# A change to a kernel

A Trainium2 kernel in Tile for eight cores. Each change is traced through the code before it is run; then its result is given, and at the end why.

## The inputs

From the reference program:

~~~python
kernel_name = 'mk_prb_d1_jaxref_r2_6b548a'
_drawn_inputs = setup_float32
def setup_float32(seed: int=0):
    np.random.seed(seed)
    _w = jnp.asarray
    def _L0_attn_setup():
        import jax, jax.numpy as jnp
        import numpy as np
        N, B, C = (144, 64, 512)
        H = 16
        P_PER_TASK = 4
        NUM_TASKS = 7
        def _prompt_mask(n, p, num_tasks, dtype):
            P = (num_tasks + 1) * p
            r = jnp.arange(n)[:, None]
            c = jnp.arange(n)[None, :]
            blocked = (c < P) & ~((r < P) & (r >= c // p * p))
            return jnp.where(blocked, -jnp.inf, 0.0).astype(dtype)
        key = jax.random.key(0)
        k1, k2, k3 = jax.random.split(key, 3)
        x = jax.random.normal(k1, (N, B, C), dtype=jnp.float32)
        Wqkv = jax.random.normal(k2, (3 * C, C), dtype=jnp.float32) * 0.02
        bqkv = jnp.zeros((3 * C,), dtype=jnp.float32)
        Wproj = jax.random.normal(k3, (C, C), dtype=jnp.float32) * 0.02
        bproj = jnp.zeros((C,), dtype=jnp.float32)
        return {'x': x, 'Wqkv': Wqkv, 'bqkv': bqkv, 'Wproj': Wproj, 'bproj': bproj}
    _L0_attn_in = _L0_attn_setup()
    def _L0_ffn_setup():
        import jax, jax.numpy as jnp
        import numpy as np
        FP8_MAX = 448.0
        SCALE = 1.0
        _FP8_DTYPE = getattr(jnp, 'float8_e4m3fn', jnp.float16)
        def quantize_e4m3(t, scale):
            return jnp.clip(t / scale, -FP8_MAX, FP8_MAX).astype(_FP8_DTYPE)
        key = jax.random.key(0)
        kx, kw = jax.random.split(key)
        B, N, C, F = (8, 2048, 512, 512)
        x = jax.random.normal(kx, (B, N, C), dtype=jnp.float32)
        weight = jax.random.normal(kw, (F, C), dtype=jnp.float32) * 0.02
        bias = jnp.zeros((F,), dtype=jnp.float32)
        return {'x': x, 'weight': weight, 'bias': bias}
    _L0_ffn_in = _L0_ffn_setup()
    _d = {'L0_attn_x': _L0_attn_in['x'], 'L0_attn_Wqkv': _L0_attn_in['Wqkv'], 'L0_attn_bqkv': _L0_attn_in['bqkv'], 'L0_attn_Wproj': _L0_attn_in['Wproj'], 'L0_attn_bproj': _L0_attn_in['bproj'], 'L0_ffn_weight': _L0_ffn_in['weight'], 'L0_ffn_bias': _L0_ffn_in['bias']}
    _x0 = _d['L0_attn_x']
    _d['L0_attn_x'] = jax.random.normal(jax.random.fold_in(jax.random.key(0), 1), (8, 2048, 512), dtype=_x0.dtype)
    del _x0
    return _d
def setup_float32(seed=0):
    import zlib
    import numpy as np
    out = dict(_drawn_inputs(seed))
    spreads = {'L0_attn_bqkv': (0.0, 0.1), 'L0_attn_bproj': (0.0, 0.1), 'L0_ffn_bias': (0.0, 0.1)}
    factors = {}
    for name, (base, spread) in spreads.items():
        noise = np.random.default_rng([zlib.crc32(name.encode()), seed]).standard_normal(out[name].shape)
        drawn = base * np.exp(spread * noise) if base else spread * noise
        out[name] = jnp.asarray(drawn.astype(out[name].dtype))
    for name, factor in factors.items():
        out[name] = (out[name] * factor).astype(out[name].dtype)
    return out
def setup_inputs():
    return {k: jnp.asarray(v).astype(jnp.bfloat16) for k, v in setup_float32(0).items()}
~~~

## The kernel

This version passes the check below.

~~~python
import ml_dtypes
import numpy as np
from concourse import bass, libnrt, mybir
from concourse.libnrt import PhysicalAddress
BF = mybir.dt.bfloat16
F32 = mybir.dt.float32
I16 = mybir.dt.int16
POOL = mybir.EngineType.Pool
SP = mybir.EngineType.SP
PE = mybir.EngineType.PE
ACTE = mybir.EngineType.Activation
DVE = mybir.EngineType.DVE
ACT = mybir.ActivationFunctionType
ALU = mybir.AluOpType
AX = mybir.AxisListType
NTOK = 8
SIZES = [1] + [2] * 6 + [1] * 3
STARTS = [sum(SIZES[:u]) for u in range(len(SIZES))]
UNITS = len(SIZES)
GMAX = max(SIZES)
HALF = [(0, 64), (64, 128)]
COLS = [(0, 256), (256, 512)]
FULL = [(0, 128)]
LAST = UNITS - 1
SB = 4
EPS = 1e-5
SCALE = 32 ** -0.5
MAGIC = 1.5 * 2.0**20
CHUNKS = {u: [(u, g, p) for g in range(SIZES[u]) for p in (HALF if u >= UNITS - 2 else FULL)] for u in range(SB, UNITS)}
SEMS = {c: SB + i for i, c in enumerate(c for u in range(SB, UNITS) for c in CHUNKS[u])}
def input_shard_spec():
    return {}
def _mask():
    r = np.arange(NTOK)[:, None]
    c = np.arange(NTOK)[None, :]
    blocked = (c < 32) & ~((r < 32) & (r >= c // 4 * 4))
    m = np.full((32, 32), -1e30, np.float32)
    for b in range(4):
        m[b * 8 : b * 8 + 8, b * 8 : b * 8 + 8] = np.where(blocked, -1e30, 0.0)
    return np.tile(m, (4, GMAX * 4))
def kernel(tc, ins, outs):
    nc = tc.nc
    x, out = ins["L0_attn_x"], outs[0]
    bufs = [nc.dram_tensor(f"recv{u}", [8, 16 * SIZES[u], 8, 512], BF, kind="Internal") for u in range(SB)]
    ident_d = nc.inline_tensor(np.eye(128, dtype=np.float32).astype(ml_dtypes.bfloat16))
    ident4_d = nc.inline_tensor(np.tile(np.eye(32, dtype=np.float32), (4, 4)).astype(ml_dtypes.bfloat16))
    mask_d = nc.inline_tensor(_mask().astype(ml_dtypes.bfloat16))
    pid = nc.sync.partition_id()
    xr = x.rearrange("n (b r) c -> r b n c", r=8)
    outr = out.rearrange("n (b r) c -> b n (r c)", r=8)
    with (
        tc.sbuf_pool(name="const", bufs=1) as cp,
        tc.sbuf_pool(name="xin", bufs=1) as xp,
        tc.sbuf_pool(name="work", bufs=2) as wp,
        tc.psum_pool(name="big", bufs=1) as pbig,
        tc.psum_pool(name="mm", bufs=4) as pmm,
    ):
        recv = {u: xp.tile([128, SIZES[u], 8, 512], BF, name=f"recv{u}") for u in range(SB, UNITS)}
        with (
            tc.collective(
                replica_groups=[list(range(8))], shared_outs=[b[:] for b in bufs] + [r[:] for r in recv.values()], sems=SB + len(SEMS)
            ) as cc,
            tc.manual_schedule(engines={PE, ACTE, DVE, POOL}),
        ):
            body(tc, nc, ins, out, cc, bufs, recv, pid, xr, outr, ident_d, ident4_d, mask_d, cp, xp, wp, pbig, pmm)
def body(tc, nc, ins, out, cc, bufs, recv, pid, xr, outr, ident_d, ident4_d, mask_d, cp, xp, wp, pbig, pmm):
    if True:
        xts = {}
        big = pbig.tile([128, 4, 512], F32, name="big")
        def load_x(u, eng):
            t = xp.tile([128, SIZES[u], 512], BF, name=f"x{u}")
            for g in range(SIZES[u]):
                b0 = (STARTS[u] + g) * 16
                eng.dma_start(out=t[:, g, :], in_=xr[bass.ds(pid, 1), b0 : b0 + 16].rearrange("r b n c -> (r b) n c"))
            xts[u] = t
        ident = cp.tile([128, 128], BF, name="ident")
        nc.scalar.dma_start(out=ident[:], in_=ident_d[:])
        def load_w(tag, shape, dt, nbufs, src):
            halves = []
            for h in range(2):
                t = wp.tile(shape, dt, name=tag, bufs=nbufs)
                t = t[:] if len(shape) == 2 else t[:].rearrange("p a b -> p (a b)")
                t = (t.bitcast(BF) if dt != BF else t).rearrange("p (t c) -> p t c", t=2)
                nc.sync.dma_start(out=t, in_=src[256 * h : 256 * h + 256, :].rearrange("(t p) c -> p t c", p=128))
                halves.append(t)
            return halves
        load_x(0, nc.sync)
        wqk = []
        for h in range(4):
            t = wp.tile([128, 2, 512], BF, name="v", bufs=4)
            (nc.scalar if h == 0 else nc.sync).dma_start(
                out=t[:], in_=ins["L0_attn_Wqkv"][256 * h : 256 * h + 256, :].rearrange("(t p) c -> p t c", p=128)
            )
            wqk.append(t)
        nc.scalar.preload_act_table_set("natural_log_exp_and_others")
        bqkv = ins["L0_attn_bqkv"]
        bq = cp.tile([128, 4], BF, name="bq")
        nc.sync.dma_start(out=bq[:], in_=bqkv[0:512].rearrange("(t p) -> p t", p=128))
        load_x(1, nc.sync)
        wv = load_w("xqT", [128, 4, 256], BF, 4, ins["L0_attn_Wqkv"][1024:1536, :])
        ident4 = cp.tile([128, 128], BF, name="ident4")
        nc.sync.dma_start(out=ident4[:], in_=ident4_d[:])
        maskb = cp.tile([128, 32 * GMAX * 4], BF, name="maskb")
        nc.sync.dma_start(out=maskb[:], in_=mask_d[:])
        wpj = load_w("oT", [128, 1024], BF, 2, ins["L0_attn_Wproj"])
        load_x(2, nc.sync)
        bv = cp.tile([128, 4], BF, name="bv")
        nc.sync.dma_start(out=bv[:], in_=bqkv[1024:1536].rearrange("(t p) -> p t", p=128))
        brow = cp.tile([1, 2, 512], BF, name="brow")
        nc.sync.dma_start(out=brow[:, 0, :], in_=ins["L0_attn_bproj"].rearrange("(o c) -> o c", o=1))
        nc.sync.dma_start(out=brow[:, 1, :], in_=ins["L0_ffn_bias"].rearrange("(o c) -> o c", o=1))
        wf = load_w("xb", [128, 512], F32, 5, ins["L0_ffn_weight"])
        for u in range(3, UNITS):
            load_x(u, nc.sync)
        warm = cp.tile([128, 512], BF, name="warm")
        nc.vector.memset(warm[:], 0.0)
        epst = cp.tile([128, 1], F32, name="epst")
        nc.vector.memset(epst[:], EPS)
        ones = cp.tile([1, 128], BF, name="ones")
        nc.vector.memset(ones[:], 1.0)
        def quant_head(src, n, tag="q"):
            cl = wp.tile([128, n], BF, name=f"{tag}_cl")
            nc.vector.tensor_scalar(cl[:], src, 448.0, -448.0, op0=ALU.min, op1=ALU.max)
            ex = wp.tile([128, n], BF, name=f"{tag}_ex", bufs=1)
            nc.vector.tensor_scalar(
                ex[:].bitcast(I16), cl[:].bitcast(I16), 0x7F80, None, op0=ALU.bitwise_and
            )
            mg = wp.tile([128, n], BF, name=f"{tag}_mg")
            nc.vector.tensor_scalar(mg[:], ex[:], 2.0**-6, MAGIC, op0=ALU.max, op1=ALU.mult)
            return cl, mg
        def quant_tail(dst, cl, mg, n, eng, tag="q"):
            sm = wp.tile([128, n], F32, name=f"{tag}_sm", bufs=1)
            eng.tensor_tensor(sm[:], cl[:], mg[:], op=ALU.add)
            eng.tensor_tensor(dst, sm[:], mg[:], op=ALU.subtract)
        xnTs, xqTs, qTs, kTs, vs, pts, oTs, ots, xbs, mvs, rss, xns, qh, ss, ds, ps_, os_ = ({} for _ in range(17))
        def stats(u, gs=None):
            G = SIZES[u]
            if u not in mvs:
                mvs[u] = wp.tile([128, G, 2], F32, name="mv")
            st = wp.tile([128, G, 6], F32, name="st")
            gs = range(G) if gs is None else gs
            for g in gs:
                nc.vector.bn_stats(st[:, g, :], xts[u][:, g, :])
            for g in gs:
                nc.vector.bn_aggr(mvs[u][:, g, :], st[:, g, :])
        def rstd(u, g0=0, g1=None):
            if u not in rss:
                rss[u] = wp.tile([128, SIZES[u]], F32, name="rs")
            rs = rss[u][:, g0 : g1 or SIZES[u]]
            nc.scalar.activation(rs, mvs[u][:, g0 : g1 or SIZES[u], 1], ACT.Ln, bias=epst[:])
            nc.scalar.activation(rs, rs, ACT.Exp, scale=-0.5)
        def norm(u):
            G = SIZES[u]
            xn = wp.tile([128, G, 512], BF, name="xn")
            for g in range(G):
                nc.vector.tensor_scalar(
                    xn[:, g, :], xts[u][:, g, :], mvs[u][:, g, 0:1], rss[u][:, g : g + 1],
                    op0=ALU.subtract, op1=ALU.mult,
                )
            xns[u] = xn
        def transp(u, evacs=None):
            G = SIZES[u]
            xnT = wp.tile([128, 4, G * 128], BF, name="xnT")
            gsets = [[g] for g in range(G)] if evacs else [range(G)]
            for n, gs in enumerate(gsets):
                t0, W = gs[0] * 128, len(gs) * 128
                ps = pmm.tile([128, 4, W], BF, name="mm")
                for g in gs:
                    for kc in range(4):
                        nc.tensor.transpose(
                            ps[:, kc, g * 128 - t0 : g * 128 - t0 + 128],
                            xns[u][:, g, kc * 128 : kc * 128 + 128],
                            ident[:],
                        )
                (evacs[n] if evacs else nc.scalar.copy)(xnT[:, :, t0 : t0 + W], ps[:])
            xnTs[u] = xnT
        def xquant_head(u):
            qh[u] = quant_head(xnTs[u][:].rearrange("p k t -> p (k t)"), SIZES[u] * 512)
        def xquant_tail(u):
            xqT = wp.tile([128, 4, SIZES[u] * 128], BF, name="xqT", bufs=4)
            quant_tail(xqT[:].rearrange("p k t -> p (k t)"), *qh[u], SIZES[u] * 512, nc.gpsimd)
            xqTs[u] = xqT
        def qk_mm(u, ct):
            G = SIZES[u]
            ps = pmm.tile([128, 2, G * 128], F32, name="mm")
            for c2 in range(2):
                for kc in range(4):
                    nc.tensor.matmul(
                        ps[:, c2, :], wqkT[:, kc, (ct + c2) * 128 : (ct + c2) * 128 + 128], xnTs[u][:, kc, :],
                        start=kc == 0, stop=kc == 3,
                    )
            return ps
        def qproj(u, halves=(0, 1)):
            if u not in qTs:
                qTs[u] = wp.tile([128, 4, SIZES[u] * 128], BF, name="qT")
            for half in halves:
                ps = qk_mm(u, half * 2)
                for c2 in range(2):
                    ct = half * 2 + c2
                    nc.scalar.activation(qTs[u][:, ct, :], ps[:, c2, :], ACT.Identity, bias=bqf[:, ct : ct + 1])
        def kproj(u, evacs=None):
            kT = wp.tile([128, 4, SIZES[u] * 128], BF, name="kT")
            for half in range(2):
                ps = qk_mm(u, 4 + half * 2)
                (evacs[half] if evacs else nc.scalar.copy)(kT[:, half * 2 : half * 2 + 2, :], ps[:])
            kTs[u] = kT
        def vproj(u, gs=None):
            G = SIZES[u]
            if u not in vs:
                vs[u] = wp.tile([128, G, 512], BF, name="v", bufs=4)
            for g in range(G) if gs is None else gs:
                ps = pmm.tile([128, 512], F32, name="mm")
                for kc in range(4):
                    nc.tensor.matmul(
                        ps[:], xnTs[u][:, kc, g * 128 : g * 128 + 128], wvT[:, kc, :], start=kc == 0, stop=kc == 3
                    )
                nc.scalar.copy(vs[u][:, g, :], ps[:])
        def scores(u, gs=None):
            G = SIZES[u]
            qT, kT = qTs[u], kTs[u]
            X = G * 4
            gs = range(G) if gs is None else gs
            if 0 in gs:
                for i in range(4):
                    nc.tensor.matmul(
                        big[:, i, 0 : X * 32],
                        ident4[32 * i : 32 * i + 32, :],
                        maskb[32 * i : 32 * i + 32, 0 : X * 32],
                        start=True, stop=False, tile_position=(32 * i, 0), skip_group_check=True,
                    )
            for g in gs:
                for ct in range(4):
                    o = (g * 4 + ct) * 32
                    for i in range(4):
                        for j in range(4):
                            t0 = g * 128 + 32 * j
                            nc.tensor.matmul(
                                big[32 * j : 32 * j + 32, i, o : o + 32],
                                qT[32 * i : 32 * i + 32, ct, t0 : t0 + 32],
                                kT[32 * i : 32 * i + 32, ct, t0 : t0 + 32],
                                start=False, stop=True, tile_position=(32 * i, 32 * j), skip_group_check=True,
                            )
            ss[u] = big[:, :, 0 : X * 32].rearrange("p i (x k) -> p i x k", k=32)
        def smax(u):
            X = SIZES[u] * 4
            mx = wp.tile([128, 4, X], F32, name="mx")
            nc.vector.reduce_max(mx[:], ss[u], axis=AX.X)
            d = wp.tile([128, 4, X, 32], F32, name="d", bufs=1)
            nc.vector.tensor_tensor(d[:], ss[u], mx[:].unsqueeze(3).to_broadcast([128, 4, X, 32]), op=ALU.subtract)
            ds[u] = d
        def sexp(u):
            p = wp.tile([128, 4, SIZES[u] * 4, 32], BF, name="p", bufs=1)
            nc.scalar.activation(p[:], ds[u][:], ACT.Exp, scale=SCALE)
            ps_[u] = p
        def snorm(u):
            X = SIZES[u] * 4
            p = ps_[u]
            z = wp.tile([128, 4, X], F32, name="z")
            nc.vector.reduce_sum(z[:], p[:], axis=AX.X)
            nc.vector.reciprocal(z[:], z[:])
            pn = wp.tile([128, 4, X, 32], BF, name="pn", bufs=1)
            nc.vector.tensor_tensor(pn[:], p[:], z[:].unsqueeze(3).to_broadcast([128, 4, X, 32]), op=ALU.mult)
            pt = wp.tile([128, 4 * X * 32], BF, name="pt", bufs=2)
            nc.vector.transpose(pt[:], pn[:].rearrange("p i x k -> p (i x k)"))
            pts[u] = pt
        def av(u, gs=None):
            G = SIZES[u]
            pt = pts[u][:].rearrange("p (i x k) -> p i x k", i=4, k=32)
            v = vs[u]
            gs = range(G) if gs is None else gs
            for g in gs:
                for ct in range(4):
                    xo = g * 4 + ct
                    for i in range(4):
                        h = ct * 4 + i
                        for j in range(4):
                            nc.tensor.matmul(
                                big[32 * i : 32 * i + 32, j, 256 + xo * 32 : 256 + xo * 32 + 32],
                                v[32 * j : 32 * j + 32, g, h * 32 : h * 32 + 32],
                                pt[32 * j : 32 * j + 32, i, xo, :],
                                start=True, stop=True, tile_position=(32 * j, 32 * i), skip_group_check=True,
                            )
            if gs[-1] != G - 1:
                return
            oT = wp.tile([128, 1024], BF, name="oT")
            oTs[u] = oT[:, 0 : G * 512].rearrange("p (c g j q) -> p c g j q", c=4, g=G, j=4)
            for g in range(G):
                nc.scalar.copy(
                    oTs[u][:, :, g, :, :].rearrange("p c j q -> p j c q"),
                    big[:, :, 256 + g * 128 : 384 + g * 128].rearrange("p j (c q) -> p j c q", c=4),
                )
        def xbias(u):
            for g in range(SIZES[u]):
                xb = wp.tile([128, 512], F32, name="xb", bufs=5)
                nc.gpsimd.tensor_tensor(xb[:], xts[u][:, g, :], bias[:], op=ALU.add)
                xbs[u, g] = xb
        pss = {}
        def ffn(u, gs=None):
            for g in range(SIZES[u]) if gs is None else gs:
                ps = pmm.tile([128, 512], F32, name="mm")
                for kc in range(4):
                    nc.tensor.matmul(
                        ps[:], xqTs[u][:, kc, g * 128 : g * 128 + 128], wfT[:, kc, :], start=kc == 0, stop=False
                    )
                pss[u, g] = ps
        def proj(u):
            G = SIZES[u]
            ot = recv[u][:, :, 0, :] if u >= SB else xp.tile([128, G, 512], BF, name=f"o{u}")
            for g in range(G):
                ps = pss[u, g]
                for ct in range(4):
                    nc.tensor.matmul(
                        ps[:], oTs[u][:, ct, g, :, :].rearrange("p j q -> p (j q)"), wpT[:, ct, :],
                        start=False, stop=ct == 3,
                    )
                nc.vector.tensor_tensor(ot[:, g, :], ps[:], xbs[u, g][:], op=ALU.add)
            ots[u] = ot
        def ffn_last():
            for h, (c0, c1) in enumerate(COLS):
                ps = pmm.tile([128, 256], F32, name="mm")
                for kc in range(4):
                    nc.tensor.matmul(ps[:], xqTs[LAST][:, kc, 0:128], wfT[:, kc, c0:c1], start=kc == 0, stop=False)
                pss[LAST, h] = ps
        def proj_last():
            ots[LAST] = recv[LAST][:, :, 0, :]
            for h, (c0, c1) in enumerate(COLS):
                ps = pss[LAST, h]
                for ct in range(4):
                    nc.tensor.matmul(
                        ps[:], oTs[LAST][:, ct, 0, :, :].rearrange("p j q -> p (j q)"), wpT[:, ct, c0:c1],
                        start=False, stop=ct == 3,
                    )
                nc.vector.tensor_tensor(ots[LAST][:, 0, c0:c1], ps[:], xbs[LAST, 0][:, c0:c1], op=ALU.add)
        def send(us):
            for arm in tc.SwitchCoreId([POOL, SP], n=128):
                me = arm.logical % 8
                base = arm.logical - me
                phys = [libnrt.logical_to_physical_core_id(base + r, arm.node_id_4) for r in range(8)]
                pa = PhysicalAddress.from_phys(phys[0], node_id=arm.node_id_4)
                tot = sum(libnrt.get_dma_mask_from_physical(phys[r], phys[0]).bit_count() for r in range(1, 8))
                if me == 0 and 0 in us:
                    cc.wait_entry_barrier(synchronizes=[b[:] for b in bufs] + [r[:] for r in recv.values()])
                mask = libnrt.get_dma_mask_from_physical(phys[me], phys[0])
                def move(dst, src, sem):
                    cc.remote_dma(
                        dst, src, remote_sem=cc.sems[sem], pid=pa.pnc, routing_id=pa.rid, dma_engine_mask=mask
                    )
                for u in us:
                    b0, G = STARTS[u] * 16, SIZES[u]
                    if me and u < SB:
                        move(bufs[u][:, :, me, :].rearrange("n (g b) c -> b n g c", g=G), ots[u][:], u)
                    elif me:
                        for c0, c1 in COLS if u == LAST else [(0, 512)]:
                            for c in CHUNKS[u]:
                                _, g, (p0, p1) = c
                                move(recv[u][p0:p1, g, me, c0:c1], recv[u][p0:p1, g, 0, c0:c1], SEMS[c])
                    elif u >= SB:
                        for c in CHUNKS[u]:
                            _, g, (p0, p1) = c
                            n = len(COLS) if u == LAST else 1
                            cc.wait_inc(cc.sems[SEMS[c]], tot * n, acquire=[recv[u][p0:p1, g, 1:, :]])
                            bg = b0 + g * 16
                            nc.sync.dma_start(
                                out=outr[bg + p0 // 8 : bg + p1 // 8],
                                in_=recv[u][p0:p1, g].rearrange("p r c -> p (r c)"),
                            )
                    else:
                        for g in range(G):
                            nc.sync.dma_start(
                                out=bufs[u][:, g * 16 : g * 16 + 16, 0, :].rearrange("n b c -> b n c"),
                                in_=ots[u][:, g, :],
                            )
                        cc.wait_inc(cc.sems[u], tot, acquire=[bufs[u][:, :, 1:, :]])
                        nc.sync.dma_start(
                            out=outr[b0 : b0 + G * 16].rearrange("(b e) n f -> b n e f", e=G),
                            in_=bufs[u][:].rearrange("n (b e) r c -> b n e (r c)", e=G),
                        )
        def wtrans(dst, src, o0, evac):
            ps = pmm.tile([128, 4, 256], BF, name="mm")
            for t in range(2):
                for kc in range(4):
                    nc.tensor.transpose(
                        ps[:, kc, t * 128 : t * 128 + 128], src[:, t, kc * 128 : kc * 128 + 128], ident[:]
                    )
            evac(dst[:, :, o0 : o0 + 256], ps[:])
        wqkT = cp.tile([128, 4, 1024], BF, name="wqkT")
        wvT = cp.tile([128, 4, 512], BF, name="wvT")
        wfT = cp.tile([128, 4, 512], BF, name="wfT")
        wpT = cp.tile([128, 4, 512], BF, name="wpT")
        vcopy, scopy = nc.vector.tensor_copy, nc.scalar.copy
        bqf = cp.tile([128, 4], F32, name="bqf")
        bias = cp.tile([128, 512], F32, name="bias")
        def quant_wf(h):
            w = wf[h].rearrange("p t c -> p (t c)")
            quant_tail(w, *quant_head(w, 1024), 1024, nc.gpsimd)
        def bvb_prep():
            bvb = cp.tile([128, 4, 128], BF, name="bvb")
            nc.vector.tensor_copy(bvb[:], bv[:].unsqueeze(2).to_broadcast([128, 4, 128]))
            return bvb
        def bias_prep(bvb):
            bps = pmm.tile([128, 512], F32, name="mm")
            for r in range(2):
                nc.tensor.matmul(bps[:], ones[:], brow[:, r, :], start=r == 0, stop=False)
            for kc in range(4):
                nc.tensor.matmul(bps[:], bvb[:, kc, :], wpT[:, kc, :], start=False, stop=kc == 3)
            nc.scalar.copy(bias[:], bps[:])
        def wffn_prep():
            wtrans(wfT, wf[0], 0, scopy)
            wtrans(wfT, wf[1], 256, scopy)
        def warm_up(n):
            for _ in range(n):
                nc.tensor.matmul(
                    big[:, 0, :], warm[:, 0:128], warm[:], start=True, stop=True, skip_group_check=True
                )
        stats(0)
        rstd(0)
        norm(0)
        warm_up(7)
        wtrans(wqkT, wqk[0], 0, scopy)
        warm_up(1)
        wtrans(wqkT, wqk[1], 256, vcopy)
        wtrans(wqkT, wqk[2], 512, scopy)
        transp(0, [vcopy])
        nc.vector.tensor_copy(bqf[:], bq[:])
        wtrans(wqkT, wqk[3], 768, scopy)
        stats(1)
        qproj(0, [0])
        rstd(1)
        qproj(0, [1])
        kproj(0, [vcopy, scopy])
        norm(1)
        wtrans(wvT, wv[0], 0, scopy)
        transp(1, [vcopy, scopy])
        scores(0)
        wtrans(wvT, wv[1], 256, scopy)
        smax(0)
        xquant_head(0)
        xquant_tail(0)
        sexp(0)
        wtrans(wpT, wpj[0], 0, vcopy)
        qproj(1, [0])
        wtrans(wpT, wpj[1], 256, vcopy)
        stats(2)
        qproj(1, [1])
        rstd(2)
        norm(2)
        snorm(0)
        kproj(1)
        bvb = bvb_prep()
        quant_wf(0)
        vproj(0)
        transp(2)
        quant_wf(1)
        vproj(1)
        bias_prep(bvb)
        xquant_head(1)
        xquant_tail(1)
        stats(3)
        xquant_head(2)
        rstd(3)
        for u in range(1, 7):
            two = SIZES[u - 1] == 2
            scores(u, [0])
            qproj(u + 1)
            scores(u, [1])
            if u == 6:
                norm(8)
                norm(9)
            smax(u)
            kproj(u + 1)
            sexp(u)
            if u == 1:
                wffn_prep()
            if u < 6:
                norm(u + 2)
                stats(u + 3)
            if u == 5:
                stats(9)
            snorm(u)
            if u >= 2:
                send([u - 2])
            xquant_tail(u + 1)
            xbias(u - 1)
            vproj(u + 1, [0])
            if SIZES[u + 1] == 2:
                av(u - 1, [0])
                vproj(u + 1, [1])
                transp(u + 2)
            else:
                transp(8)
                av(u - 1, [0])
                transp(9)
            if u < 6:
                xquant_head(u + 2)
            if u < 6:
                rstd(u + 3)
            if u == 5:
                rstd(9)
            ffn(u - 1, [0])
            if two:
                av(u - 1, [1])
                ffn(u - 1, [1])
            proj(u - 1)
        scores(7)
        smax(7)
        xquant_head(8)
        xquant_head(9)
        qproj(8)
        sexp(7)
        kproj(8)
        snorm(7)
        send([5])
        xbias(6)
        xquant_tail(8)
        xquant_tail(9)
        xbias(7)
        xbias(8)
        xbias(9)
        av(6, [0])
        vproj(8)
        av(6, [1])
        ffn(6, [0])
        scores(8)
        smax(8)
        sexp(8)
        ffn(6, [1])
        proj(6)
        snorm(8)
        av(7)
        ffn(7)
        proj(7)
        qproj(9)
        kproj(9)
        scores(9)
        smax(9)
        sexp(9)
        ffn(8)
        av(8)
        vproj(9)
        snorm(9)
        proj(8)
        ffn_last()
        av(9)
        proj_last()
        send([6, 7, 8, 9])
~~~

## The check

Each version is built for the chip and then run in the instruction-level simulator with its race detector on. The run must end, and the outputs must be finite and agree with the reference within bounds. A version can fail by a data race, a semaphore race, a deadlock, NaN or inf, wrong values, a read of memory that it has not written, or a refusal by the build. The simulator fills memory that was never written with NaN and refuses most reads of bytes that still belong to an earlier tile. Tile gives a tile its slot at its first write; tiles of one tag take their slots in the order in which the code first writes them, while other ready work may be reordered; a deadlock over slots is found when the kernel is built. The race detector takes semaphore waits and drains, with what follows from them, as order. Queue order serves between TensorE's matmuls and transposes, except in the row-tile case below; on another engine it does not order a compute instruction's write after an earlier compute instruction's read, whatever the distance. It also counts as data races, when nothing orders them, two engines on one PSUM bank and 32-partition quadrant, reads included; two matmuls from different row tiles of one tiling mode into one bank and quadrant; and two Pool instructions in which different Q7 cores both read or both write the same 16 partitions, the cores being counted from each operand's start partition. A wait on an engine's compute instruction covers its earlier compute instructions. Most reads of SBUF or PSUM bytes last written under another tensor's name are refused, padding included.

## Change 1, to the kernel above

~~~diff
--- before.py
+++ after.py
@@ -102,14 +102,14 @@
         nc.sync.dma_start(out=ident4[:], in_=ident4_d[:])
         maskb = cp.tile([128, 32 * GMAX * 4], BF, name="maskb")
         nc.sync.dma_start(out=maskb[:], in_=mask_d[:])
+        wf = load_w("xb", [128, 512], F32, 5, ins["L0_ffn_weight"])
+        load_x(2, nc.sync)
         wpj = load_w("oT", [128, 1024], BF, 2, ins["L0_attn_Wproj"])
-        load_x(2, nc.sync)
         bv = cp.tile([128, 4], BF, name="bv")
         nc.sync.dma_start(out=bv[:], in_=bqkv[1024:1536].rearrange("(t p) -> p t", p=128))
         brow = cp.tile([1, 2, 512], BF, name="brow")
         nc.sync.dma_start(out=brow[:, 0, :], in_=ins["L0_attn_bproj"].rearrange("(o c) -> o c", o=1))
         nc.sync.dma_start(out=brow[:, 1, :], in_=ins["L0_ffn_bias"].rearrange("(o c) -> o c", o=1))
-        wf = load_w("xb", [128, 512], F32, 5, ins["L0_ffn_weight"])
         for u in range(3, UNITS):
             load_x(u, nc.sync)
         warm = cp.tile([128, 512], BF, name="warm")
@@ -434,29 +434,29 @@
         scores(0)
         wtrans(wvT, wv[1], 256, scopy)
         smax(0)
+        quant_wf(0)
+        qproj(1, [0])
+        stats(2)
+        quant_wf(1)
+        qproj(1, [1])
+        rstd(2)
+        sexp(0)
+        norm(2)
+        kproj(1)
         xquant_head(0)
         xquant_tail(0)
-        sexp(0)
-        wtrans(wpT, wpj[0], 0, vcopy)
-        qproj(1, [0])
-        wtrans(wpT, wpj[1], 256, vcopy)
-        stats(2)
-        qproj(1, [1])
-        rstd(2)
-        norm(2)
         snorm(0)
-        kproj(1)
-        bvb = bvb_prep()
-        quant_wf(0)
         vproj(0)
         transp(2)
-        quant_wf(1)
+        wtrans(wpT, wpj[0], 0, scopy)
+        wtrans(wpT, wpj[1], 256, vcopy)
+        bvb = bvb_prep()
         vproj(1)
         bias_prep(bvb)
         xquant_head(1)
         xquant_tail(1)
+        xquant_head(2)
         stats(3)
-        xquant_head(2)
         rstd(3)
         for u in range(1, 7):
             two = SIZES[u - 1] == 2
~~~

### Trace

1. Hunks.
   - Loads: `wf = load_w("xb", ...)` and `load_x(2, nc.sync)` now come before `wpj`. Tags xb (5 slots), oT (2 slots) and tile x2 keep their shapes.
   - Prologue: the two `quant_wf` calls move up to just after `smax(0)`; `sexp(0)` moves after `rstd(2)`; `xquant_head/tail(0)` move after `kproj(1)`; the wpT transposes move after `transp(2)`, the first with `scopy` instead of `vcopy`; `bvb_prep` follows them; `xquant_head(2)` goes before `stats(3)`. Touched: q_cl/q_mg (2 slots), q_ex/q_sm (1), xqT (4), xnT (2), mm (4 banks), p/d (1).

2. Loads. Does any tag change which tile goes first? xb still begins wf0, wf1, and the first `xbias` tile is third. oT still begins wpj0, wpj1, and the third is oT(0). Both pairs get fresh slots, so these SP loads wait on no compute. `wf` is bound before every use. Each tile is viewed as [128,2,512] BF, the same bytes that `quant_wf` reads flat as 1024 columns. `bv` and `brow` are still written by their own DMAs ahead of `bvb_prep` and `bias_prep`.

3. The q_cl/q_mg rotation was x0, wf0, wf1, x1, x2. It becomes wf0, wf1, x0, x1, x2. Can DVE stall on a slot that Pool frees only after later DVE work?
   - x0's head takes wf0's slot. wf0's tail on Pool needs only wf0's head and the single q_sm slot, both earlier.
   - x1 takes wf1's slot, freed by the second Pool tail.
   - x2 takes x0's slot, freed by the x0 tail, written before it.
   - Pool runs wf0, wf1, x0, x1, then in u=1 the x2 tail, then `xbias(0)`. Head 3 takes x1's slot, already freed. Every wait points backwards in program order. q_ex is read on DVE by the `mg` line, and its next writer is the next head; the slot release that Tile tracks orders the reuse.

4. Is quantising wf in place safe? `cl` is computed from w on DVE, `mg` from `ex`, and Pool's subtract then writes w. That write depends on `sm` and therefore on `cl`, so the read of w is complete. The reader of the result is `wffn_prep()` in u=1, later in order. All Pool operands start at partition 0 over 128 partitions, so each Q7 core keeps its own 16 partitions throughout; no two cores share any.

5. xqT: wv0, wv1, xqT0, xqT1 fill four slots. xqT2 is written in u=1 and takes wv0's slot, whose transposes on PE precede. xqT3 in u=2 takes wv1's, also done.

6. xnT has two slots. `transp(2)` first writes the slot of xnT(0). Are all readers of xnT(0) already written? qproj(0) and kproj(0) are earlier, `xquant_head(0)` stands before `snorm(0)`, and `vproj(0)` stands just before `transp(2)`. Its ACT copy waits for DVE's head 0. DVE before that head waits in `norm(2)` for `rstd(2)`, which ACT executes ahead of `sexp(0)`, kproj(1) and the copy. No circle.

7. ACT/DVE cross-waits around the moved `sexp(0)`: it needs `ds[0]` from `smax(0)`, earliest on DVE. `snorm(0)` waits for `p`, which is on ACT before kproj(1)'s copies. `rstd(2)` needs `stats(2)`, on DVE before `quant_wf(1)`. For mv and rs with two slots, unit 2 takes unit 0's, last read by `norm(0)`; unit 3 takes unit 1's, last read by `norm(1)`. `stats(3)` behind `xquant_head(2)` waits only through transp(2)'s ACT copy.

8. mm banks in PE order: wvT1, q1a, q1b, k1 (two), v0, t2, wp0, wp1, v1 (two), bias. Each tile is 2 KiB, four slots. wp1's evacuation sits on DVE behind `snorm(0)`; v1's second tile and bias wait for earlier evacuations only. Tiles of different engines are in different banks; a reused bank waits for its reader.

9. wpT: columns 0:256 are now written by ACT, 256:512 by DVE, disjoint. `bias_prep` reads both and `bvb`, all written earlier. `scopy` from PSUM bf16 to SBUF bf16 is legal, as ScalarE reads PSUM at any dtype. `oT(0)` in u=1 waits for the wpj transposes, which still precede it.

10. v slots: vproj(0) takes wqk0's, transposed long before. `big` is untouched between scores(0) and scores(1); smax(0) reads it in between and Tile orders that. Remote sends, `cc.sems` counts and arithmetic are unaltered, so values should not move.

11. Weighing: no slot wait points forwards, and each moved read follows its writer. The riskiest new access is transp(2)'s write over xnT(0) now that `xquant_head(0)` comes late; it is closed by that head's place ahead of `transp(2)`. The forecast is a pass.

Verdict before the run: it passes the check (chance of passing: 95 in 100).

### Result

The version passed the check.

## Why change 1 passed

A near version was refused by the build:

~~~text
AssertionError: tensor_scalar on nc.gpsimd: op0=bitwise_and and op1=bypass must each be one of bypass, add, subtract, mult, max, min, is_equal, is_gt, is_ge, is_le, is_lt, the Pool engine's TENSOR_SCALAR op set (neuron-cc: NCC_IXCG966 "Instruction engine check failed (Pool)"; a bit-vector op pair is a Vector-engine-only form there, NCC_IBIR766). not_equal and the bit-vector ops run on nc.vector.tensor_scalar; divide, pow, mod and abs_max on neither engine's tensor_scalar
~~~

From that version to this one (the hunks that bear on the fault; one other is left out):

~~~diff
--- before.py
+++ after.py
@@ -119,13 +119,13 @@
         ones = cp.tile([1, 128], BF, name="ones")
         nc.vector.memset(ones[:], 1.0)
-        def quant_head(src, n, eng, tag="q"):
+        def quant_head(src, n, tag="q"):
             cl = wp.tile([128, n], BF, name=f"{tag}_cl")
-            eng.tensor_scalar(cl[:], src, 448.0, -448.0, op0=ALU.min, op1=ALU.max)
+            nc.vector.tensor_scalar(cl[:], src, 448.0, -448.0, op0=ALU.min, op1=ALU.max)
             ex = wp.tile([128, n], BF, name=f"{tag}_ex", bufs=1)
-            eng.tensor_scalar(
+            nc.vector.tensor_scalar(
                 ex[:].bitcast(I16), cl[:].bitcast(I16), 0x7F80, None, op0=ALU.bitwise_and
             )
             mg = wp.tile([128, n], BF, name=f"{tag}_mg")
-            eng.tensor_scalar(mg[:], ex[:], 2.0**-6, MAGIC, op0=ALU.max, op1=ALU.mult)
+            nc.vector.tensor_scalar(mg[:], ex[:], 2.0**-6, MAGIC, op0=ALU.max, op1=ALU.mult)
             return cl, mg
         def quant_tail(dst, cl, mg, n, eng, tag="q"):
@@ -176,5 +176,5 @@
             xnTs[u] = xnT
         def xquant_head(u):
-            qh[u] = quant_head(xnTs[u][:].rearrange("p k t -> p (k t)"), SIZES[u] * 512, nc.vector)
+            qh[u] = quant_head(xnTs[u][:].rearrange("p k t -> p (k t)"), SIZES[u] * 512)
         def xquant_tail(u):
             xqT = wp.tile([128, 4, SIZES[u] * 128], BF, name="xqT", bufs=4)
@@ -393,5 +393,5 @@
         def quant_wf(h):
             w = wf[h].rearrange("p t c -> p (t c)")
-            quant_tail(w, *quant_head(w, 1024, nc.gpsimd, "w"), 1024, nc.gpsimd, "w")
+            quant_tail(w, *quant_head(w, 1024), 1024, nc.gpsimd)
         def bvb_prep():
             bvb = cp.tile([128, 4, 128], BF, name="bvb")
@@ -432,22 +432,22 @@
         wtrans(wvT, wv[0], 0, scopy)
         transp(1, [vcopy, scopy])
-        quant_wf(0)
-        quant_wf(1)
         scores(0)
         wtrans(wvT, wv[1], 256, scopy)
         smax(0)
+        quant_wf(0)
+        qproj(1, [0])
+        stats(2)
+        quant_wf(1)
+        qproj(1, [1])
+        rstd(2)
+        sexp(0)
+        norm(2)
+        kproj(1)
         xquant_head(0)
         xquant_tail(0)
-        qproj(1, [0])
-        stats(2)
-        qproj(1, [1])
-        sexp(0)
-        rstd(2)
-        norm(2)
         snorm(0)
-        kproj(1)
         vproj(0)
         transp(2)
-        wtrans(wpT, wpj[0], 0, vcopy)
+        wtrans(wpT, wpj[0], 0, scopy)
         wtrans(wpT, wpj[1], 256, vcopy)
         bvb = bvb_prep()
~~~

The near version failed on engine legality. It called `quant_head(w, 1024, nc.gpsimd, "w")`, so `eng.tensor_scalar(... op0=ALU.bitwise_and)` was issued on Pool, and the message states that `bitwise_and` is outside Pool's TENSOR_SCALAR op set and that bit-vector ops run on `nc.vector.tensor_scalar`. The rule comes from the message.

The passing version issues all three head operations as `nc.vector.tensor_scalar`. Of the quantisation, only `quant_tail` goes to `nc.gpsimd`, with `add` and `subtract` in `tensor_tensor`.

That choice brings the weight heads onto DVE and the weight quantisation onto the shared tags q_cl, q_mg (2 slots), q_ex and q_sm (1 slot), where the near version had separate "w" tags. The place that could most easily have broken is therefore the rotation wf0, wf1, x0, x1, x2: with two slots, each head takes the slot of the tile two heads back, which here is released by a Pool tail already written. `xquant_head(0)` stands after both `quant_wf` calls, and `xquant_tail(0)`, `xquant_tail(1)` precede `xquant_head(2)` and the loop, so each wait points backwards.

`xquant_head(0)` also stands before `transp(2)`, whose xnT tile takes the slot of unit 0.

On a chip. No chip run of this version is shown, and a pass in the simulator leaves that open.

The trace in hindsight. The forecast was right. Steps 3 and 6 decided it: the q_cl/q_mg rotation and the xnT slot. Step 4 put `cl` on DVE and the subtract on Pool, but no step checked the heads' ops against the engine's op set, the point on which the near version failed; the heads were printed as `nc.vector.tensor_scalar`.

Step 8's list omits no mm tile from wvT1 to bias, and "wp1's evacuation sits on DVE behind `snorm(0)`; v1's second tile and bias wait for earlier evacuations only" holds. Its "each tile is 2 KiB" also holds: 4 x 256 BF, 2 x 256 F32 and 512 F32 are each 2,048 bytes. Step 1 is wrong to put both `quant_wf` calls just after `smax(0)`: the second stands after `qproj(1, [0])` and `stats(2)`, as step 7 has it. Step 7's "waits only through transp(2)'s ACT copy" is false in "only": `xquant_head(2)`, ahead of `stats(3)` on DVE, also waits for Pool's x0 tail to free its q_cl and q_mg slots, as step 3 has it. Neither slip changes the forecast, since that tail is written earlier.

The result settles the doubts on slot cycles and on the ACT/DVE cross-waits.

To carry over. When quantisation work is moved between Pool and DVE, check each `tensor_scalar` op against the engine's op set, bit-vector ops first, then replay the rotation of any tags the moved work now shares.
